# A change to a kernel

A Trainium2 kernel in Tile for eight cores. Each change is traced through the code before it is run; then its result is given, and at the end why.

## The inputs

From the reference program:

~~~python
kernel_name = 'mk_metaformer_d1_conv_nchw1024_r2_adc235'
~~~

The reference program's inputs, by name, type and shape, before any split over the cores:

~~~text
x: bfloat16 [4, 512, 24, 24]
L0_conv_global_token: bfloat16 [1, 1, 128]
L0_conv_in_proj_w: bfloat16 [512, 128]
L0_conv_conv_w: bfloat16 [256, 4]
L0_conv_conv_b: bfloat16 [256]
L0_conv_x_proj_w: bfloat16 [40, 256]
L0_conv_dt_proj_w: bfloat16 [256, 8]
L0_conv_dt_proj_b: bfloat16 [256]
L0_conv_A_log: bfloat16 [256, 16]
L0_conv_D: bfloat16 [256]
L0_conv_out_proj_w: bfloat16 [128, 256]
L0_ffn_memory_tokens: bfloat16 [256, 128, 512]
L0_ffn_memory_router: bfloat16 [512, 256]
~~~

## The kernel

This version passes the check below.

~~~python
import numpy as np
import concourse.bass as bass
from concourse import mybir
DT = mybir.dt
ACT = mybir.ActivationFunctionType
OP = mybir.AluOpType
F32, BF, F16, U32, I32 = DT.float32, DT.bfloat16, DT.float16, DT.uint32, DT.int32
UNITS = [384, 480, 480, 480, 480]
CHUNKS = [(0, 0, 384), (1, 0, 480), (2, 0, 480), (3, 0, 480), (4, 0, 288), (4, 288, 192)]
NST = 16
HW = 576
LOOK = 10
DVE_HC = set(range(92, 96))
LAG = 5
def input_shard_spec():
    batch = ("core_a", "core_b")
    return {
        "x": (batch, None, None, None),
        "L0_conv_dt_proj_w": ("hbm", None),
        "L0_conv_dt_proj_b": ("hbm",),
        "L0_conv_A_log": ("hbm", None),
        "L0_conv_D": ("hbm",),
        "L0_conv_out_proj_w": (None, "hbm"),
    }
def kernel(tc, ins, outs):
    nc = tc.nc
    x = ins["x"]
    out = outs[0]
    NU, NCH = len(UNITS), len(CHUNKS)
    ut0 = [sum(UNITS[:i]) for i in range(NU)]
    uhw0 = [t // 4 for t in ut0]
    unhw = [t // 4 for t in UNITS]
    cL = [c[2] for c in CHUNKS]
    nhw = [c // 4 for c in cL]
    hw0 = [sum(nhw[:i]) for i in range(NCH)]
    n8 = [n // 8 for n in nhw]
    groups = [list(range(8))]
    from contextlib import ExitStack
    es = ExitStack()
    with es:
        def sb(name, bufs=1):
            return es.enter_context(tc.tile_pool(name=name, bufs=bufs))
        cst = sb("cst")
        wk2 = sb("wk2", 2)
        wk3 = sb("wk3", 3)
        wk4 = sb("wk4", 4)
        wdA = sb("wdA", LOOK + 2)
        whc = sb("whc", LAG + 3)
        ps = es.enter_context(tc.tile_pool(name="ps", bufs=1, space=bass.MemoryType.PSUM))
        psd = es.enter_context(tc.tile_pool(name="psd", bufs=3, space=bass.MemoryType.PSUM))
        def misc(shape, name):
            return ps.tile(shape, F32, name=name, tag="misc", bufs=4)
        def py_tile(shape):
            return ps.tile(shape, F32, name="py", tag="py", bufs=1)
        rcv0 = cst.tile([128, 8, 4], F32, name="rcv0")
        snd1 = [cst.tile([128, 8, 4 * n8[i]], BF, name=f"snd1_{i}") for i in range(NCH)]
        rcv1 = [cst.tile([128, 8, 4 * n8[i]], BF, name=f"rcv1_{i}") for i in range(NCH)]
        res = [cst.tile([128, 16, nhw[i]], BF, name=f"res_{i}") for i in range(NCH)]
        snd2 = [cst.tile([128, 16, n8[i]], BF, name=f"snd2_{i}") for i in range(NCH)]
        rcv3 = cst.tile([128, 8, 256], BF, name="rcv3")
        cdram = [nc.dram_tensor(f"c_scr{i}", [NST, UNITS[i]], BF) for i in range(NU)]
        shared = [rcv0[:], rcv3[:]] + [t[:] for t in rcv1] + [t[:] for t in res]
        cc = es.enter_context(tc.collective(replica_groups=groups, shared_outs=shared, sems=2 + 2 * NCH))
        s_e0, s_e3 = cc.sems[0], cc.sems[1]
        s_e1 = cc.sems[2:2 + NCH]
        s_e2 = cc.sems[2 + NCH:2 + 2 * NCH]
        es.enter_context(tc.manual_schedule())
        xv = x[0].rearrange("(c r) h w -> c r (h w)", r=4)
        xt = cst.tile([128, 4, HW], BF, name="xt")
        alog = cst.tile([128, NST], BF, name="alog")
        nc.scalar.dma_start(out=alog[:], in_=ins["L0_conv_A_log"][:, :])
        nc.sync.dma_start(out=xt[:, :, 0:unhw[0]], in_=xv[:, :, 0:unhw[0]])
        w_all = cst.tile([128, 4, 128], BF, name="w_all")
        nc.sync.dma_start(out=w_all[:], in_=ins["L0_conv_in_proj_w"][:, :].rearrange("(b e) d -> e b d", b=4))
        cw_all = cst.tile([128, 2, 4], BF, name="cw_all")
        nc.sync.dma_start(out=cw_all[:], in_=ins["L0_conv_conv_w"][:, :].rearrange("(b e) k -> e b k", b=2))
        cb_all = cst.tile([128, 2, 1], BF, name="cb_all")
        nc.sync.dma_start(out=cb_all[:], in_=ins["L0_conv_conv_b"][:].rearrange("(b e o) -> e b o", b=2, o=1))
        tok = cst.tile([128, 1], BF, name="tok")
        nc.sync.dma_start(out=tok[:], in_=ins["L0_conv_global_token"][0].rearrange("o d -> d o"))
        xw_all = cst.tile([40, 2, 128], BF, name="xw_all")
        nc.sync.dma_start(out=xw_all[:], in_=ins["L0_conv_x_proj_w"][:, :].rearrange("j (b e) -> j b e", b=2))
        dtw = cst.tile([128, 8], BF, name="dtw")
        nc.sync.dma_start(out=dtw[:], in_=ins["L0_conv_dt_proj_w"][:, :])
        dtb = cst.tile([128, 1], BF, name="dtb")
        nc.sync.dma_start(out=dtb[:], in_=ins["L0_conv_dt_proj_b"][:].unsqueeze(1))
        nc.sync.dma_start(out=xt[:, :, unhw[0]:HW], in_=xv[:, :, unhw[0]:HW])
        dD = cst.tile([128, 1], BF, name="dD")
        nc.sync.dma_start(out=dD[:], in_=ins["L0_conv_D"][:].unsqueeze(1))
        wo = cst.tile([128, 128], BF, name="wo")
        nc.sync.dma_start(out=wo[:], in_=ins["L0_conv_out_proj_w"][:, :])
        mk = np.ones((8, 128, 2), np.float32)
        for s in range(8):
            for ci in range(2):
                for j in range(n8[ci]):
                    if 1 <= hw0[ci] + s * n8[ci] + j <= 128:
                        mk[s, [b * n8[ci] + j for b in range(4)], ci] = 0.0
        rtr = cst.tile([128, 4, 256], BF, name="rtr")
        nc.sync.dma_start(out=rtr[:], in_=ins["L0_ffn_memory_router"][:, :].rearrange("(c r) m -> c r m", r=4))
        pid = nc.sync.partition_id()
        r64 = nc.sync.snap((pid % 2) * 64)
        lnmask = cst.tile([128, 2], F32, name="lnmask")
        nc.sync.dma_start(out=lnmask[:], in_=nc.inline_tensor(mk, "k_mk")[bass.ds(pid, 1)].rearrange("o k c -> (o k) c"))
        ident = cst.tile([128, 128], BF, name="ident")
        nc.gpsimd.memset(ident[:], 1.0)
        nc.gpsimd.affine_select(
            out=ident[:], in_=ident[:], pattern=[[-1, 128]], compare_op=OP.is_equal, fill=0.0, base=0, channel_multiplier=1
        )
        cM1 = cst.tile([128, 128], F16, name="cM1")
        nc.vector.memset(cM1[:], -1.0 / 512)
        cM1w = cst.tile([128, 512], F16, name="cM1w")
        nc.vector.memset(cM1w[:], 0.0)
        ones512 = cst.tile([128, 1], BF, name="ones512")
        nc.vector.memset(ones512[:], 1.0 / 512)
        vpid = nc.vector.partition_id()
        vhalf = nc.vector.snap(vpid % 2)
        vother = nc.vector.snap((vpid + 1) % 2)
        vbatch = nc.vector.snap(vpid // 2)
        xn = cst.tile([128, 4 + 2304], F16, name="xn")
        nc.vector.memset(xn[:, 0:3], 0.0)
        hst = cst.tile([128, NST, 480], BF, name="hst")
        uT = [cst.tile([128, 2, 514], F16, name=f"u{k}") for k in range(3)]
        dtuT = [cst.tile([128, 514], BF, name=f"dtu{k}") for k in range(2)]
        pads = [cst.tile([128, 4, 4, 128], BF, name=f"pad{k}") for k in range(2)]
        nc.gpsimd.memset(pads[0][:], 0.0)
        for t_ in uT:
            nc.gpsimd.memset(t_[:, :, 480:514], 0.0)
        for t_ in dtuT:
            nc.gpsimd.memset(t_[:, 480:514], 0.0)
        cM0 = cst.tile([128, 128], F16, name="cM0")
        nc.vector.tensor_scalar(out=cM0[:], in0=ident[:], scalar1=-1.0 / 512, scalar2=None, op0=OP.add)
        id16 = cst.tile([128, 128], F32, name="id16")
        nc.vector.tensor_scalar(out=id16[:], in0=ident[:], scalar1=1.0 / 16, scalar2=None, op0=OP.mult)
        halfid = cst.tile([128, 128], BF, name="halfid")
        nc.vector.tensor_scalar(out=halfid[:], in0=ident[:], scalar1=0.5, scalar2=None, op0=OP.mult)
        mask64 = cst.tile([128, 64], BF, name="mask64")
        nc.vector.tensor_tensor(mask64[:], ident[:, 0:64], ident[:, 64:128], op=OP.add)
        m32 = cst.tile([128, 32], BF, name="m32")
        nc.vector.tensor_tensor(m32[:], mask64[:, 0:32], mask64[:, 32:64], op=OP.add)
        mask32 = cst.tile([128, 32, 16], BF, name="mask32")
        nc.vector.tensor_copy(mask32[:], m32[:].unsqueeze(2).to_broadcast([128, 32, 16]))
        nc.gpsimd.memset(pads[1][:], 0.0)
        onesf = cst.tile([128, 128], F32, name="onesf")
        nc.gpsimd.memset(onesf[:], 1.0 / 512)
        one1 = cst.tile([1, 64], F32, name="one1")
        nc.gpsimd.memset(one1[:], 1.0)
        warm = cst.tile([128, 1], F32, name="warm")
        nc.scalar.activation(warm[:], ones512[:], ACT.Exp)
        ex0 = cst.tile([128, NST], F32, name="ex0")
        nc.scalar.activation(ex0[:], alog[:], ACT.Exp)
        nc.scalar.activation(warm[:], ones512[:], ACT.Silu)
        def spin(k):
            pw = misc([128, 512], "spin")
            for _ in range(k):
                nc.tensor.matmul(pw[:], cM1[:], cM1w[:], start=True, stop=True)
        st = {}
        epsT = cst.tile([128, 2], F32, name="epsT")
        nc.gpsimd.memset(epsT[:, 0:1], 1e-6)
        nc.gpsimd.memset(epsT[:, 1:2], 1e-5)
        def rsqrt16_pool(v, c, n, nm):
            a = wk3.tile([n, 1], F32, name=f"a_{nm}")
            y = wk3.tile([n, 3], F32, name=f"y_{nm}")
            b = wk3.tile([n, 2], F32, name=f"b_{nm}")
            nc.scalar.activation(a[:], v, ACT.Identity, bias=epsT[0:n, c:c + 1])
            yield 2
            nc.gpsimd.tensor_scalar(
                out=y[:, 0:1].bitcast(I32), in0=a[:].bitcast(I32), scalar1=-0.5, scalar2=float(0x5F3759DF), op0=OP.mult, op1=OP.add
            )
            yield 1
            for k, c_ in ((0, 3.0), (1, 12.0)):
                nc.gpsimd.tensor_scalar(out=b[:, k:k + 1], in0=y[:, k:k + 1], scalar1=y[:, k:k + 1], scalar2=a[:], op0=OP.mult, op1=OP.mult)
                yield 1
                nc.gpsimd.tensor_scalar(
                    out=y[:, k + 1:k + 2], in0=b[:, k:k + 1], scalar1=c_, scalar2=y[:, k:k + 1], op0=OP.subtract, op1=OP.mult
                )
                yield 1
            return y[:, 2:3]
        def rsqrt16(v, eps, n, nm):
            a = wk3.tile([n, 1], F32, name=f"a_{nm}")
            y = wk3.tile([n, 3], F32, name=f"y_{nm}")
            b = wk3.tile([n, 2], F32, name=f"b_{nm}")
            nc.vector.tensor_scalar(out=a[:], in0=v, scalar1=eps, scalar2=None, op0=OP.add)
            yield 1
            nc.vector.tensor_scalar(
                out=y[:, 0:1].bitcast(I32), in0=a[:].bitcast(I32), scalar1=-0.5, scalar2=float(0x5F3759DF), op0=OP.mult, op1=OP.add
            )
            for k, c in ((0, 3.0), (1, 12.0)):
                yield 1
                nc.vector.scalar_tensor_tensor(out=b[:, k:k + 1], in0=y[:, k:k + 1], scalar=a[:], in1=y[:, k:k + 1], op0=OP.mult, op1=OP.mult)
                yield 1
                nc.vector.scalar_tensor_tensor(out=y[:, k + 1:k + 2], in0=b[:, k:k + 1], scalar=c, in1=y[:, k:k + 1], op0=OP.subtract, op1=OP.mult)
            return y[:, 2:3]
        def ln_in(j):
            n, h0_ = unhw[j], uhw0[j]
            pc = misc([128, 4, n], "pc")
            for r in range(4):
                for q in range(4):
                    nc.tensor.matmul(pc[:, r, :], (cM0 if q == r else cM1)[:], xt[:, q, h0_:h0_ + n], start=(q == 0), stop=(q == 3))
            yield 1
            sq = wk2.tile([128, 4, n], BF, name="sq")
            nc.scalar.activation(sq[:], pc[:], ACT.Square)
            yield 1
            pv = misc([128, 1 + n], "pv")
            for r in range(4):
                nc.tensor.matmul(pv[0:n, 0:1], sq[:, r, :], ones512[:], start=(r == 0), stop=(r == 3))
            yield 1 if j > 1 else 2
            if j < 2:
                y = yield from rsqrt16(pv[0:n, 0:1], 1e-6, n, "in")
                yield 1
            else:
                y = yield from rsqrt16_pool(pv[0:n, 0:1], 0, n, "in")
            nc.tensor.matmul(pv[:, 1:1 + n], y.to_broadcast([n, 128]), id16[0:n, 0:n], start=True, stop=True)
            yield 1
            rsb = wk2.tile([128, n], F32, name="rsb")
            nc.scalar.activation(rsb[:], pv[:, 1:1 + n], ACT.Copy)
            yield 2
            xo = xn[:, 4 + ut0[j]:4 + ut0[j] + UNITS[j]].rearrange("p (h q w s) -> p q s h w", q=2, w=24, s=2)
            pcv = pc[:].rearrange("p (q s) (h w) -> p q s h w", q=2, w=24)
            rsv = rsb[:].rearrange("p (h w) -> p h w", w=24)
            for q in range(2):
                for s in range(2):
                    nc.vector.tensor_tensor(xo[:, q, s], pcv[:, q, s], rsv, op=OP.mult)
        def in_proj(j):
            L = UNITS[j]
            o = 1 if j == 0 else 0
            lo = 0 if j == 0 else ut0[j] + 1
            Lc = L + o
            u = uT[j % 3]
            st[j] = dict(u=u, o=o, Lc=Lc)
            for b in range(2):
                pu = misc([128, Lc], "pu")
                for k in range(4):
                    nc.tensor.matmul(pu[:], wk[:, b, k, :], xn[:, lo + k:lo + k + Lc], start=(k == 0), stop=(k == 3))
                yield 1
                nc.scalar.activation(u[:, b, 0:Lc], pu[:], ACT.Silu, bias=cbf[:, b:b + 1])
        def z_of(j):
            L = UNITS[j]
            pz = misc([128, L], "pz")
            nc.tensor.matmul(pz[:], wzT[:], xn[:, 4 + ut0[j]:4 + ut0[j] + L], start=True, stop=True)
            yield 1
            g = wk3.tile([128, L], BF, name="g")
            nc.scalar.activation(g[:], pz[:], ACT.Silu)
            st[j]["g"] = g
        def dt_of(j):
            u, Lc = st[j]["u"], st[j]["Lc"]
            pd = misc([128, Lc], "pd")
            for b in range(2):
                nc.tensor.matmul(pd[:], wdt[:, b, :], u[:, b, 0:Lc], start=(b == 0), stop=(b == 1))
            yield 1
            dtt = wk4.tile([128, Lc], F32, name="dtt")
            nc.scalar.activation(dtt[:], pd[:], ACT.Softplus, bias=dtbf[:])
            st[j]["dt"] = dtt
        def c_of(j, eng):
            L, u, o = UNITS[j], st[j]["u"], st[j]["o"]
            pC = misc([16, L], "pC")
            for b in range(2):
                nc.tensor.matmul(pC[:], xwT[:, b, 24:40], u[:, b, o:o + L], start=(b == 0), stop=(b == 1))
            yield 1
            cs_ = wk2.tile([16, L], BF, name="c_sb")
            if eng is nc.vector:
                eng.tensor_copy(cs_[:], pC[:])
            else:
                eng.activation(cs_[:], pC[:], ACT.Copy)
            nc.sync.dma_start(out=cdram[j][:, :], in_=cs_[:])
            crep = wk2.tile([128, NST, L], BF, name="crep")
            for k in range(4):
                nc.sync.dma_start(
                    out=crep[:, 4 * k:4 * k + 4, :].rearrange("p n t -> p (n t)"),
                    in_=cdram[j][4 * k:4 * k + 4, :].rearrange("n t -> (n t)").unsqueeze(0).to_broadcast([128, 4 * L]),
                )
            st[j]["crep"] = crep
        def b_of(j, eng):
            L, u, o = UNITS[j], st[j]["u"], st[j]["o"]
            nb = (L + 127) // 128
            pB = misc([128, nb, 16], "pB")
            for k in range(nb):
                cs = slice(o + 128 * k, o + 128 * k + 128)
                for b in range(2):
                    nc.tensor.matmul(pB[:, k, :], u[:, b, cs], xwT[:, b, 8:24], start=(b == 0), stop=(b == 1))
            yield 1
            bT = wk2.tile([128, nb, 16], BF, name="bT")
            if eng is nc.vector:
                eng.tensor_copy(bT[:], pB[:])
            else:
                eng.activation(bT[:], pB[:], ACT.Copy)
            yield 2
            Bd = wk2.tile([128, nb, 32, 16], BF, name="Bd")
            st[j]["Bd"] = Bd
            for k in range(0, nb, 2):
                kk = min(2, nb - k)
                nc.vector.tensor_tensor(
                    Bd[:, k:k + kk],
                    mask32[:].unsqueeze(1).to_broadcast([128, kk, 32, 16]),
                    bT[:, k:k + kk, :].unsqueeze(2).to_broadcast([128, kk, 32, 16]),
                    op=OP.mult,
                )
                yield 1
        def dtu_of(j, eng):
            L, u, o, Lc, dtt = UNITS[j], st[j]["u"], st[j]["o"], st[j]["Lc"], st[j]["dt"]
            nb = (L + 127) // 128
            dtu = dtuT[j % 2]
            eng.tensor_tensor(dtu[:, 0:Lc], dtt[:], u[:, 0, 0:Lc], op=OP.mult)
            yield 2
            pad = pads[j % 2]
            halves = (nc.vector, nc.scalar) if j == 0 else (nc.scalar,)
            pTs = []
            for e_ in halves:
                pT = misc([128, nb, 128], "pT")
                for k in range(nb):
                    nc.tensor.matmul(pT[:, k, :], dtu[:, o + 128 * k:o + 128 * k + 128], ident[:], start=True, stop=True)
                pTs.append(pT)
            yield 1
            for a in range(4):
                rows = slice(32 * a, 32 * a + 32)
                e_, pT = halves[a % len(halves)], pTs[a % len(halves)]
                if e_ is nc.scalar:
                    nc.scalar.activation(pad[rows, 0:nb, a, :], pT[rows], ACT.Copy)
                else:
                    e_.tensor_copy(pad[rows, 0:nb, a, :], pT[rows])
            st[j]["pad"] = pad
        dAs, pbs, hcs = {}, {}, {}
        def decay(g):
            i, n = divmod(g, NST)
            j, off, L = CHUNKS[i]
            o = st[j]["o"] + off
            dA = wdA.tile([128, L], F32, name="dA")
            nc.scalar.activation(dA[:], st[j]["dt"][:, o:o + L], ACT.Exp, scale=Aneg[:, n:n + 1])
            dAs[g] = dA
        def inject(g):
            i, n = divmod(g, NST)
            j, off, L = CHUNKS[i]
            pb = psd.tile([128, L], F32, name="pb")
            pad, Bd = st[j]["pad"], st[j]["Bd"]
            for q in range(L // 32):
                k, a = divmod(q + off // 32, 4)
                nc.tensor.matmul(pb[:, 32 * q:32 * q + 32], pad[:, k, a, :], Bd[:, k, :, n], start=True, stop=True)
            pbs[g] = pb
        def scan(g):
            i, n = divmod(g, NST)
            j, off, L = CHUNKS[i]
            h = hst[:, n, 0:L]
            nc.vector.tensor_tensor_scan(h, dAs.pop(g)[:], pbs.pop(g)[:], st["h"][n], op0=OP.mult, op1=OP.add)
            st["h"][n] = hst[:, n, L - 1:L]
            hc = whc.tile([128, L], BF, name="hc")
            eng = nc.vector if g in DVE_HC else nc.gpsimd
            eng.tensor_tensor(hc[:], h, st[j]["crep"][:, n, off:off + L], op=OP.mult)
            hcs[g] = hc
        def readout(g):
            i, n = divmod(g, NST)
            j, off, L = CHUNKS[i]
            if n == 0:
                st["py", i] = py_tile([128, L])
                o = st[j]["o"] + off
                nc.tensor.matmul(st["py", i][:], diagD[:], st[j]["u"][:, 0, o:o + L], start=True, stop=False)
            nc.tensor.matmul(st["py", i][:], ident[:], hcs.pop(g)[:], start=False, stop=(n == NST - 1))
        def finish_chunk(i):
            j, off, L = CHUNKS[i]
            n = nhw[i]
            yg = wk2.tile([128, L], BF, name="yg")
            nc.vector.tensor_tensor(yg[:], st["py", i][:], st[j]["g"][:, off:off + L], op=OP.mult)
            yield 1
            po = misc([128, 4, n], "po")
            ygv = yg[:].rearrange("p (h q w s) -> p q s h w", q=2, w=24, s=2)
            for r in range(4):
                nc.tensor.matmul(po[:, r, :], woT[:], ygv[:, r // 2, r % 2], start=True, stop=False)
                nc.tensor.matmul(po[:, r, :], halfid[:], xt[:, r, hw0[i]:hw0[i] + n], start=False, stop=True)
            yield 1
            pov = po[:].rearrange("p r (s j) -> p s r j", s=8)
            nc.scalar.activation(snd1[i][:].rearrange("p s (r j) -> p s r j", r=4), pov, ACT.Copy)
            yield 1
            inc = cc.remote_dma_broadcast_einops(rcv1[i][:], snd1[i][:], remote_sem=s_e1[i], rearrange="R p S f -> S p R f")
            if i == 0:
                e0 = cst.tile([128, 4], F32, name="e0")
                nc.vector.tensor_copy(e0[:], po[:, :, 0])
                yield 1
                inc0 = cc.remote_dma_broadcast_einops(rcv0[:], e0[:], remote_sem=s_e0, repeat="R p f -> S p R f")
            if i == NCH - 2:
                yield 3
            yield 2
            cc.wait_inc(s_e1[i], inc, acquire=[rcv1[i][:]])
            if i == 0:
                cc.wait_inc(s_e0, inc0, acquire=[rcv0[:]])
            m = n8[i]
            k = 4 * m
            last = i == NCH - 1
            rv = rcv1[i][:].rearrange("p (b e) f -> p b e f", e=2)
            if last:
                t = wk2.tile([128, 4, k], BF, name="t2")
                nc.vector.tensor_tensor(t[:], rv[:, :, 0], rv[:, :, 1], op=OP.add)
            def centered():
                pc = misc([128, 4, 4, m], "pc2")
                for r in range(4):
                    for q in range(4):
                        for e in range(2):
                            nc.tensor.matmul(
                                pc[:, r], (cM0 if q == r else cM1)[:], rv[:, :, e, q * m:(q + 1) * m],
                                start=(q == 0 and e == 0), stop=(q == 3 and e == 1),
                            )
                return pc[:].rearrange("p r b j -> p r (b j)")
            pc = centered()
            yield 1
            sq = wk2.tile([128, 4, k], BF, name="sq2")
            nc.scalar.activation(sq[:], pc, ACT.Square)
            yield 1
            pv = misc([128, 1 + k], "pv2")
            for r in range(4):
                nc.tensor.matmul(pv[0:k, 0:1], sq[:, r], ones512[:], start=(r == 0), stop=(r == 3))
            yield 1
            if last:
                y = yield from rsqrt16(pv[0:k, 0:1], 1e-5, k, "out")
            else:
                y = yield from rsqrt16_pool(pv[0:k, 0:1], 1, k, "out")
            if i < 2:
                ym = wk2.tile([k, 1], F32, name="ym")
                nc.gpsimd.tensor_tensor(ym[:], y, lnmask[0:k, i:i + 1], op=OP.mult)
                y = ym[:]
                yield 1
            if not last:
                pc = centered()
            nc.tensor.matmul(pv[:, 1:1 + k], y.to_broadcast([k, 128]), id16[0:k, 0:k], start=True, stop=True)
            yield 1
            rs = wk2.tile([128, k], F32, name="rsb2")
            nc.scalar.activation(rs[:], pv[:, 1:1 + k], ACT.Copy)
            yield 2
            ln = wk2.tile([128, 4, 4, m], BF, name="ln2")
            nc.vector.tensor_tensor(
                ln[:].rearrange("p r b j -> p r (b j)"),
                pc,
                rs[:].unsqueeze(1).to_broadcast([128, 4, k]),
                op=OP.mult,
            )
            yield 1
            lnv = ln[:].rearrange("p r b j -> p b r j")
            if last:
                tv = t[:].rearrange("p b (r j) -> p b r j", r=4)
                nc.vector.tensor_tensor(snd2[i][:].rearrange("p (b r) j -> p b r j", r=4), lnv, tv, op=OP.add)
            else:
                pS = misc([128, 4, 4 * m], "pS")
                nc.tensor.matmul(pS[:], ident[:], rv[:, :, 0], start=True, stop=False)
                nc.tensor.matmul(pS[:], ident[:], rv[:, :, 1], start=False, stop=False)
                nc.tensor.matmul(pS[:].rearrange("p b (r j) -> p b r j", r=4), ident[:], lnv, start=False, stop=True)
                yield 1
                nc.scalar.activation(snd2[i][:].rearrange("p (b r) j -> p b (r j)", r=4), pS[:], ACT.Copy)
                yield 1
            inc = 0
            for q in range(2):
                a = slice(8 * q, 8 * q + 8)
                inc += cc.remote_dma_broadcast_einops(
                    res[i][:, a, :].rearrange("p a (s j) -> p a s j", s=8), snd2[i][:, a, :], remote_sem=s_e2[i],
                    repeat="R p a j -> S p a R j",
                )
            yield 4
            cc.wait_inc(s_e2[i], inc, acquire=[res[i][:]])
            if i >= 2:
                yield from store(i)
        ov = out.rearrange("b (c r) h w -> c b r (h w)", r=4)
        def store_one(i, b):
            (nc.scalar if i == NCH - 1 and b % 2 else nc.sync).dma_start(
                out=ov[:, b, :, hw0[i]:hw0[i] + nhw[i]], in_=res[i][:, 4 * b:4 * b + 4, :]
            )
        def store(i):
            for b in range(4):
                store_one(i, b)
            yield 0
        def router():
            own = rcv0[:].rearrange("p (b e) r -> p b e r", e=2)[:, bass.ds(vbatch, 1)]
            t0 = cst.tile([128, 4], F32, name="t0")
            nc.vector.tensor_tensor(t0[:], own[:, 0, 0], own[:, 0, 1], op=OP.add)
            yield 1
            pm = misc([128, 4], "pm")
            nc.tensor.matmul(pm[:, 0:4], onesf[:], t0[:], start=True, stop=True)
            yield 4
            mean = cst.tile([128, 1], F32, name="mean")
            nc.vector.reduce_sum(mean[:], pm[:], axis=mybir.AxisListType.X)
            yield 1
            xc = cst.tile([128, 4], F32, name="xc0")
            nc.vector.tensor_scalar(out=xc[:], in0=t0[:], scalar1=mean[:], scalar2=None, op0=OP.subtract)
            yield 1
            sq = cst.tile([128, 4], F32, name="sq0")
            nc.vector.tensor_tensor(sq[:], xc[:], xc[:], op=OP.mult)
            yield 1
            pv = misc([128, 4], "pv0")
            nc.tensor.matmul(pv[:], onesf[:], sq[:], start=True, stop=True)
            yield 4
            var = cst.tile([128, 1], F32, name="var0")
            nc.vector.reduce_sum(var[:], pv[:], axis=mybir.AxisListType.X)
            yield 1
            rstd = yield from rsqrt16_pool(var[:], 1, 128, "r")
            x0 = cst.tile([128, 4], F32, name="x0")
            nc.vector.tensor_scalar(out=x0[:], in0=xc[:], scalar1=rstd, scalar2=1.0 / 16, op0=OP.mult, op1=OP.mult)
            yield 1
            xh = cst.tile([128, 4], BF, name="xh")
            nc.vector.tensor_copy(xh[:], x0[:])
            yield 1
            xl = cst.tile([128, 4], BF, name="xl")
            nc.vector.tensor_tensor(xl[:], x0[:], xh[:], op=OP.subtract)
            yield 1
            psc = misc([1, 256], "psc")
            k = 0
            for v in (xh, xl):
                for r in range(4):
                    nc.tensor.matmul(psc[:], v[:, r:r + 1], rtr[:, r, :], start=(k == 0), stop=(k == 7))
                    k += 1
            yield 4
            sc = cst.tile([1, 256], F32, name="sc")
            nc.vector.tensor_copy(sc[:], psc[:])
            yield 1
            top = cst.tile([1, 8], F32, name="top")
            idx = cst.tile([1, 8], U32, name="idx")
            nc.vector.max(top[:], sc[:])
            yield 1
            nc.vector.max_index(idx[:], top[:], sc[:])
            yield 1
            mem = cst.tile([128, 4, 512], BF, name="mem")
            mt = ins["L0_ffn_memory_tokens"]
            for k in range(8):
                v = nc.sync.value_load(idx[0:1, k:k + 1], min_val=0, max_val=255)
                nc.sync.dma_start(
                    out=mem[64 * (k % 2):64 * (k % 2) + 64, k // 2, :],
                    in_=mt[bass.ds(v, 1), bass.ds(r64, 64), :].rearrange("o t d -> (o t) d"),
                )
            st["mem"] = mem
            nm = cst.tile([1, 1], F32, name="nm")
            nc.vector.tensor_scalar(out=nm[:], in0=top[:, 0:1], scalar1=-1.0, scalar2=None, op0=OP.mult)
            yield 1
            ex = cst.tile([1, 8], F32, name="ex")
            nc.scalar.activation(ex[:], top[:], ACT.Exp, bias=nm[:])
            yield 2
            sm = cst.tile([1, 1], F32, name="sm")
            nc.vector.reduce_sum(sm[:], ex[:], axis=mybir.AxisListType.X)
            yield 1
            rc = cst.tile([1, 1], F32, name="rc")
            nc.vector.reciprocal(rc[:], sm[:])
            yield 1
            wts = cst.tile([1, 2, 4], F32, name="wts")
            nc.vector.tensor_scalar(
                out=wts[:].rearrange("p e k -> p k e"), in0=ex[:].rearrange("p (k e) -> p k e", e=2), scalar1=rc[:], scalar2=None, op0=OP.mult
            )
            yield 1
            pw = misc([128, 4], "pwt")
            nc.tensor.matmul(pw[0:64, :], one1[:], wts[:, 0, :], start=True, stop=True)
            nc.tensor.matmul(pw[64:128, :], one1[:], wts[:, 1, :], start=True, stop=True)
            yield 4
            wcol = cst.tile([128, 4], F32, name="wcol")
            nc.vector.tensor_copy(wcol[:], pw[:])
            yield 1
            st["wcol"] = wcol
        def combine():
            mem, wcol = st["mem"], st["wcol"]
            wd = cst.tile([128, 4, 64], BF, name="wd")
            for k in range(4):
                nc.vector.tensor_scalar(out=wd[:, k, :], in0=mask64, scalar1=wcol[:, k:k + 1], scalar2=None, op0=OP.mult)
            yield 1
            pm = misc([128, 4, 64], "pmem")
            for r in range(4):
                for k in range(4):
                    nc.tensor.matmul(
                        pm[:, r, :], mem[:, k, :].rearrange("p (c r) -> p r c", r=4)[:, r], wd[:, k, :], start=(k == 0), stop=(k == 3)
                    )
            cm = cst.tile([128, 256], BF, name="cm")
            nc.scalar.activation(cm[:], pm[:].rearrange("p r t -> p (r t)"), ACT.Copy)
            yield 1
            inc = cc.remote_dma_broadcast_einops(rcv3[:], cm[:], remote_sem=s_e3, repeat="R p f -> S p R f")
            yield 6
            cc.wait_inc(s_e3, inc, acquire=[rcv3[:]])
            yield 1
            for i in range(2):
                yield from add_memory(i)
        def add_memory(i):
            lo, hi = max(1, hw0[i]), min(129, hw0[i] + nhw[i])
            for b in range(4):
                dst = res[i][:, 4 * b:4 * b + 4, lo - hw0[i]:hi - hw0[i]]
                pM = misc([128, 4, hi - lo], "pM")
                for e in range(2):
                    a, z = max(lo, 1 + 64 * e), min(hi, 65 + 64 * e)
                    if a >= z:
                        continue
                    src = rcv3[:, 2 * b + e, :].rearrange("p (r t) -> p r t", r=4)[:, :, a - 1 - 64 * e:z - 1 - 64 * e]
                    nc.tensor.matmul(pM[:, :, a - lo:z - lo], ident[:], dst[:, :, a - lo:z - lo], start=True, stop=False)
                    nc.tensor.matmul(pM[:, :, a - lo:z - lo], ident[:], src, start=False, stop=True)
                yield 1
                nc.scalar.activation(dst, pM[:], ACT.Copy)
                store_one(i, b)
                yield 1
        def run(gen):
            for _ in gen:
                pass
        def step(gen, k=1):
            for _ in range(k):
                next(gen, None)
        spin(5)
        ln0 = ln_in(0)
        step(ln0, 2)
        spin(1)
        step(ln0)
        cwf = cst.tile([128, 2, 4], F32, name="cwf")
        wp = cst.tile([128, 2, 128], BF, name="wp")
        cbf = cst.tile([128, 2], F32, name="cbf")
        xwp = cst.tile([40, 2, 128], BF, name="xwp")
        wz = cst.tile([128, 128], BF, name="wz")
        order = ((0, vhalf), (1, vother))
        for s, v in order:
            nc.vector.tensor_copy(cwf[:, s:s + 1, :], cw_all[:, bass.ds(v, 1), :])
        diag = cst.tile([128, 2, 4, 128], BF, name="diag")
        def cdiag(s, k):
            nc.vector.tensor_scalar(out=diag[:, s, k, :], in0=ident[:], scalar1=cwf[:, s, k:k + 1], scalar2=None, op0=OP.mult)
        nc.vector.tensor_copy(wp[:, 0:1, :], w_all[:, bass.ds(vhalf, 1), :])
        for k in range(4):
            cdiag(0, k)
        wk = cst.tile([128, 2, 4, 128], F16, name="wk")
        def fold(s):
            pw = misc([128, 512], "pw")
            nc.tensor.matmul(pw[:], wp[:, s, :], diag[:, s].rearrange("p k e -> p (k e)"), start=True, stop=True)
            nc.scalar.activation(wk[:, s].rearrange("p k e -> p (k e)"), pw[:], ACT.Copy)
        fold(0)
        nc.vector.tensor_copy(wp[:, 1:2, :], w_all[:, bass.ds(vother, 1), :])
        step(ln0)
        cdiag(1, 0)
        step(ln0)
        cdiag(1, 1)
        step(ln0)
        cdiag(1, 2)
        step(ln0)
        cdiag(1, 3)
        step(ln0)
        fold(1)
        for s, v in order:
            nc.vector.tensor_copy(cbf[:, s:s + 1].unsqueeze(2), cb_all[:, bass.ds(v, 1), :])
        step(ln0, 2)
        nc.vector.tensor_copy(xn[:, 3:4], tok[:])
        for s, v in order:
            nc.vector.tensor_copy(xwp[:, s:s + 1, :], xw_all[:, bass.ds(v, 1), :])
        px = misc([128, 512], "px")
        for s in range(2):
            nc.tensor.matmul(px[:, 40 * s:40 * s + 40], xwp[:, s, :], ident[0:40, 0:40], start=True, stop=True)
        nc.tensor.matmul(px[0:8, 128:256], dtw[:], ident[:], start=True, stop=True)
        spin(2)
        run(ln0)
        proj = in_proj(0)
        step(proj)
        xwT = cst.tile([128, 2, 40], BF, name="xwT")
        nc.vector.tensor_copy(xwT[:], px[:, 0:80].rearrange("p (a b) -> p a b", a=2))
        dtwT = cst.tile([8, 128], BF, name="dtwT")
        nc.vector.tensor_copy(dtwT[:], px[0:8, 128:256])
        pdw = misc([128, 512], "pdw")
        for s in range(2):
            nc.tensor.matmul(pdw[:, 128 * s:128 * s + 128], xwp[0:8, s, :], dtwT[:], start=True, stop=True)
        step(proj)
        wdt = cst.tile([128, 2, 128], F16, name="wdt")
        nc.vector.tensor_copy(wdt[:], pdw[:, 0:256].rearrange("p (a b) -> p a b", a=2))
        dtbf = cst.tile([128, 1], F32, name="dtbf")
        nc.vector.tensor_copy(dtbf[:], dtb[:])
        Aneg = cst.tile([128, NST], F32, name="Aneg")
        nc.vector.tensor_scalar(out=Aneg[:], in0=ex0[:], scalar1=-1.0, scalar2=None, op0=OP.mult)
        run(proj)
        nc.scalar.activation(warm[:], ones512[:], ACT.Softplus)
        run(dt_of(0))
        run(c_of(0, nc.vector))
        run(b_of(0, nc.vector))
        pg = misc([128, 16], "pg")
        for b in range(2):
            nc.tensor.matmul(
                pg[:], st[0]["u"][:, b, 0:1].to_broadcast([128, 128]), xwT[:, b, 8:24], start=(b == 0), stop=(b == 1)
            )
        nc.scalar.activation(warm[:], ones512[:], ACT.Exp)
        decay(0)
        run(dtu_of(0, nc.vector))
        dg = cst.tile([128, 1], F32, name="dg")
        nc.vector.tensor_copy(dg[:], dtuT[0][:, 0:1])
        h0 = cst.tile([128, 16], F32, name="h0")
        nc.vector.tensor_scalar(out=h0[:], in0=pg[:], scalar1=dg[:], scalar2=None, op0=OP.mult)
        st["h"] = [h0[:, n:n + 1] for n in range(NST)]
        ln1 = ln_in(1)
        Df = cst.tile([128, 1], F32, name="Df")
        diagD = cst.tile([128, 128], BF, name="diagD")
        wzT = cst.tile([128, 128], BF, name="wzT")
        woT = cst.tile([128, 128], BF, name="woT")
        def late_weights():
            nc.vector.tensor_copy(Df[:], dD[:])
            nc.vector.tensor_copy(wz[:].unsqueeze(1), w_all[:, bass.ds(vhalf + 2, 1), :])
            yield 1
            nc.vector.tensor_scalar(out=diagD[:], in0=ident[:], scalar1=Df[:], scalar2=None, op0=OP.mult)
            pt = misc([128, 512], "pt")
            nc.tensor.matmul(pt[:, 0:128], wz[:], ident[:], start=True, stop=True)
            nc.tensor.matmul(pt[:, 128:256], wo[:], ident[:], start=True, stop=True)
            yield 1
            nc.scalar.activation(wzT[:], pt[:, 0:128], ACT.Copy)
            nc.scalar.activation(woT[:], pt[:, 128:256], ACT.Copy)
        total = NST * NCH
        due = []
        def fast(gen, k):
            i = 0
            for d in gen:
                i += d
                if i >= k:
                    yield i // k
                    i %= k
        def at(g, gen):
            due.append([g, gen])
        def unit(j):
            st["hold"] = True
            yield from in_proj(j)
            if j == 1:
                yield from z_of(0)
            yield from z_of(j)
            yield from dt_of(j)
            st["hold"] = False
            at(g, b_of(j, nc.scalar))
            at(g, c_of(j, nc.scalar))
            at(g + 1, dtu_of(j, nc.gpsimd if j > 1 else nc.vector))
        at(0, late_weights())
        at(0, fast(ln1, 2))
        at(5, unit(1))
        for j in range(2, NU):
            b = NST * (j - 2)
            at(b + 6, ln_in(j))
            at(b + 21, unit(j))
        at(30, fast(router(), 3))
        at(54, combine())
        for i in range(NCH):
            at(NST * (i + 1) + LAG + 1, finish_chunk(i))
        nxt = 1
        def emit_decays(k):
            nonlocal nxt
            while k and nxt < total and nxt <= g + LOOK and not st.get("hold") and "dt" in st.get(CHUNKS[nxt // NST][0], {}):
                decay(nxt)
                nxt += 1
                k -= 1
        g = 0
        emit_decays(2)
        inject(0)
        inject(1)
        step(ln1, 3)
        while g < total + LAG or due:
            for d in list(due):
                while d[0] <= g:
                    k = next(d[1], None)
                    if k is None:
                        due.remove(d)
                        break
                    d[0] += k
            emit_decays(2)
            if g + 2 < total:
                inject(g + 2)
            if g < total:
                scan(g)
            if 0 <= g - LAG < total:
                readout(g - LAG)
            g += 1
~~~

## The check

Each version is built for the chip and then run in the instruction-level simulator with its race detector on. The run must end, and the outputs must be finite and agree with the reference within bounds. A version can fail by a data race, a semaphore race, a deadlock, NaN or inf, wrong values, a read of memory that it has not written, or a refusal by the build. The simulator fills memory that was never written with NaN and refuses most reads of bytes that still belong to an earlier tile. Tile gives a tile its slot at its first write; tiles of one tag take their slots in the order in which the code first writes them, while other ready work may be reordered; a deadlock over slots is found when the kernel is built. The race detector takes semaphore waits and drains, with what follows from them, as order. Queue order serves between TensorE's matmuls and transposes, except in the row-tile case below; on another engine it does not order a compute instruction's write after an earlier compute instruction's read, whatever the distance. It also counts as data races, when nothing orders them, two engines on one PSUM bank and 32-partition quadrant, reads included; two matmuls from different row tiles of one tiling mode into one bank and quadrant; and two Pool instructions in which different Q7 cores both read or both write the same 16 partitions, the cores being counted from each operand's start partition. A wait on an engine's compute instruction covers its earlier compute instructions. Most reads of SBUF or PSUM bytes last written under another tensor's name are refused, padding included.

## Change 1, to the kernel above

~~~diff
--- before.py
+++ after.py
@@ -173,7 +173,7 @@
                 nc.gpsimd.tensor_scalar(
                     out=y[:, k + 1:k + 2], in0=b[:, k:k + 1], scalar1=c_, scalar2=y[:, k:k + 1], op0=OP.subtract, op1=OP.mult
                 )
-                yield 1
+                yield 1 + k
             return y[:, 2:3]
         def rsqrt16(v, eps, n, nm):
             a = wk3.tile([n, 1], F32, name=f"a_{nm}")
@@ -376,7 +376,7 @@
                 inc0 = cc.remote_dma_broadcast_einops(rcv0[:], e0[:], remote_sem=s_e0, repeat="R p f -> S p R f")
             if i == NCH - 2:
                 yield 3
-            yield 2
+            yield 3
             cc.wait_inc(s_e1[i], inc, acquire=[rcv1[i][:]])
             if i == 0:
                 cc.wait_inc(s_e0, inc0, acquire=[rcv0[:]])
@@ -486,6 +486,7 @@
             nc.vector.reduce_sum(var[:], pv[:], axis=mybir.AxisListType.X)
             yield 1
             rstd = yield from rsqrt16_pool(var[:], 1, 128, "r")
+            yield 6
             x0 = cst.tile([128, 4], F32, name="x0")
             nc.vector.tensor_scalar(out=x0[:], in0=xc[:], scalar1=rstd, scalar2=1.0 / 16, op0=OP.mult, op1=OP.mult)
             yield 1
@@ -613,6 +614,7 @@
             nc.tensor.matmul(pw[:], wp[:, s, :], diag[:, s].rearrange("p k e -> p (k e)"), start=True, stop=True)
             nc.scalar.activation(wk[:, s].rearrange("p k e -> p (k e)"), pw[:], ACT.Copy)
         fold(0)
+        spin(2)
         nc.vector.tensor_copy(wp[:, 1:2, :], w_all[:, bass.ds(vother, 1), :])
         step(ln0)
         cdiag(1, 0)
@@ -656,15 +658,19 @@
         nc.scalar.activation(warm[:], ones512[:], ACT.Softplus)
         run(dt_of(0))
         run(c_of(0, nc.vector))
-        run(b_of(0, nc.vector))
+        bgen = b_of(0, nc.vector)
+        step(bgen, 2)
         pg = misc([128, 16], "pg")
         for b in range(2):
             nc.tensor.matmul(
                 pg[:], st[0]["u"][:, b, 0:1].to_broadcast([128, 128]), xwT[:, b, 8:24], start=(b == 0), stop=(b == 1)
             )
         nc.scalar.activation(warm[:], ones512[:], ACT.Exp)
+        dgen = dtu_of(0, nc.vector)
+        step(dgen, 2)
+        run(bgen)
+        run(dgen)
         decay(0)
-        run(dtu_of(0, nc.vector))
         dg = cst.tile([128, 1], F32, name="dg")
         nc.vector.tensor_copy(dg[:], dtuT[0][:, 0:1])
         h0 = cst.tile([128, 16], F32, name="h0")
@@ -709,12 +715,12 @@
             at(g, c_of(j, nc.scalar))
             at(g + 1, dtu_of(j, nc.gpsimd if j > 1 else nc.vector))
         at(0, late_weights())
-        at(0, fast(ln1, 2))
+        at(1, fast(ln1, 3))
         at(5, unit(1))
         for j in range(2, NU):
             b = NST * (j - 2)
-            at(b + 6, ln_in(j))
-            at(b + 21, unit(j))
+            at(b - 2 if j > 2 else 2, ln_in(j))
+            at(b + 17, unit(j))
         at(30, fast(router(), 3))
         at(54, combine())
         for i in range(NCH):
~~~

### Trace

1. Hunks in order.
 - `rsqrt16_pool`: `yield 1 + k` makes the last yield 2. No tile changes.
 - `finish_chunk`: `yield 3` before the waits on `s_e1[i]` and, for chunk 0, `s_e0`.
 - `router`: `yield 6` before `x0`.
 - `spin(2)` after `fold(0)`: one more `misc` tile.
 - Before the loop: `b_of(0)` and `dtu_of(0)` are interleaved around `pg`, and `decay(0)` moves after them. This touches `misc`, `Bd`, `pads[0]` and `dtuT[0]`.
 - `at(...)`: `ln1` becomes `fast(ln1, 3)` from g=1. `ln_in(2)` starts at 2, `ln_in(3)` at 14, `ln_in(4)` at 30. Units 2, 3, 4 start at 17, 33, 49.

2. Is `xn` of unit 1 written in code before `unit(1)` at g=5? After `step(ln1, 3)` the remaining yields are 1,1,1,1,1 (`rsqrt16`), 1, 1, 2. `fast` with k=3 takes three at g=1, three at g=2, and the 1 and the 2 at g=3. The `tensor_tensor` into `xo` is issued at g=4. Closed by that count.

3. `ln_in(2)`: pc at g=2, sq 3, pv 4, `a` 5, first estimate 7, then 8, 9, 10, 11 (yields 2), matmul 13, rsb 14, `xo` 16. `unit(2)` reads at 17. For j=3 and 4 the writes fall at 28 and 44, the reads at 33 and 49. `in_proj(j)` reads `xn` up to column `ut0+L+4` exclusive, where the next unit's writes begin, so an early `ln_in(j+1)` does not overlap it.

4. Do earlier units overwrite shared buffers that are still to be read?
 - Unit 2 writes `pads[0]` at g=25; the last inject of unit 0 is issued at g=13.
 - Unit 3 writes `pads[1]` at 41; inject(31) is at 29. Unit 4 writes `pads[0]` at 57; inject(47) is at 45.
 - `uT[0]` is rewritten at g=34; its last read, the `diagD` matmul of chunk 0, is at g=5. `uT[1]` is rewritten at 50; its last read is at 21.
 - `crep` has two slots: `crep(2)` at 22 follows scan(15), `crep(3)` at 38 follows scan(31), `crep(4)` at 54 follows scan(47).
 - `Bd` and `g` clear.
 Are the results ready? inject(16) is at g=14; unit 1's second `Bd` block and its pad copy are issued at 14, and `due` runs before `inject`. inject(64) at 62 has its pad at 57. Closed.

5. Decays: the first 13 are issued by g=4. The hold of g=5 to 9 consumes up to scan(9), so `dAs.pop(g)` finds its tile. The later holds are no longer and start up to ten ahead. At most 11 `dA` are live out of `LOOK + 2` = 12.

6. Preamble. `step(bgen, 2)` issues pB and bT, so pB is finished. Then `pg`, then `step(dgen, 2)` writes dtu and two pT: three `misc` live. `run(bgen)` fills `Bd`, `run(dgen)` fills `pads[0]`, and `decay(0)` comes after. `inject(0)` follows all of these, as do `dg` and `h0`. The new `spin(2)` adds a tile to pc, pv and pw: four, which fits `bufs=4`. Its operands `cM1`, `cM1w` are set earlier.

7. Router. inc0 is sent at g=26, and the wait with `acquire=[rcv0[:]]` moves to 29; the router starts at 30. Running `fast(..., 3)`: t0 and pm at 30, mean 31, xc, sq, pv 32 (skip to 34), var and `a` 34, pool steps 35 and 36, the new yield at 37 (skip to 39), x0..xl 39, psc 40, sc 41, mem DMAs 42, pwt 44, wcol 45, `st["wcol"]` 46. `combine` reads it at 54. Closed.

8. Chunk 1: yg 38, po 39, snd1 40, sent 41, wait 44, y2 53, centered 56, pS 60, `res` sent 62, waited at 66. `combine` waits for `rcv3` at 62, `add_memory(0)` runs 63 to 70 and `add_memory(1)` starts at 71, after 66. Chunk 0's `res` is waited at 51. The later waits keep their order.

9. Do `misc` slots run out? At 24: pc(3), pv(3), po(0), pT(2), four. At 32: pc(4) until 44, pv(4) until 42, router pv0 until 34, finish(0) pv2 until 42: four. At 33 `unit(3)` asks for a fifth, pu. Is it a cycle? The slot comes from `reduce_sum(var...)` on VectorE at g=34. That needs pv0's matmul at 32, and scans up to 33 need inject(33), issued at 31. Nothing on that path needs pu, so the matmul only waits.

10. At 40, psc is asked while pc(4), pv(4), pv2(0) and po(1) live. po(1) is released by ScalarE's snd1 copy, issued at 40 after psc in code, needing only the po matmuls of 39. Decays ahead of it on ScalarE need old scans, whose injects precede psc. Then pT(3) at 40 waits for `sc` at 41: VectorE ahead of it has `Bd(3)` and scan(40), whose inject was at 38, so it gets there. Then finish(0)'s second `centered()` at 41 waits for pT(3)'s pad copy at 41, which needs only pT. At 42 both pv tiles go. No cycle.

11. Such a wait on a release written later in code is needed already by `py` with `bufs=1`: readout(16) at 21 asks before yg(0) at 22. Does new work put a cycle there? VectorE ahead of yg at 22, 38, 54, 70, 86 must not need TensorE work issued after that readout. At 38 the router is between 37 and 39; at 54 `combine` puts `wd` ahead, which needs wcol of 45. At the others nothing new is on VectorE. Closed.

12. Later `misc` counts: g=56 pv(1), centered(1), po(2), pT(4), four; g=71 pM, pv(2), centered(2), po(3), four; from 76 at most three. `hc` has at most six live of eight at 33 and 40, so Pool does not stall either.

13. Races: every changed access goes through tiles whose dependencies are tracked in the order of the code, and the remote semaphores keep one send group and one wait each. No new operand lies on a forbidden memory; the Trainium skill bars GpSimd from PSUM, and the pool chain still takes `a` from a ScalarE copy into SBUF.

14. Weighing: the riskiest new accesses are pu of unit 3 at 33 and the psc, pT, centered sequence at 40 and 41, which want a fifth bank. They are closed by `var`, snd1, `sc` and the pad copy, none of which needs the blocked matmul. The residual risk is a slot deadlock. The forecast is a pass.

Verdict before the run: it passes the check (chance of passing: 83 in 100).

### Result

The version passed the check.

## Why change 1 passed

A near version read memory that it had not written, or went out of bounds:

~~~text
concourse.bass_interp.WorkerFailure: Worker process crashed during simulation: 1 (exit code 1), 2 (exit code 1), 3 (exit code 1), 4 (exit code 1), 5 (exit code 1), 6 (exit code 1), 7 (exit code 1), 8 (exit code 1)
Worker 1 raised RuntimeError: Attempt to read data for sbuf tensor xn_189 (id: 49) accessed memory that's partially uninitialized
(The other workers' errors are in this exception's `raised`, and on stderr.)
~~~

From that version to this one:

~~~diff
--- before.py
+++ after.py
@@ -659,5 +659,6 @@
         run(dt_of(0))
         run(c_of(0, nc.vector))
-        run(b_of(0, nc.vector))
+        bgen = b_of(0, nc.vector)
+        step(bgen, 2)
         pg = misc([128, 16], "pg")
         for b in range(2):
@@ -666,6 +667,9 @@
             )
         nc.scalar.activation(warm[:], ones512[:], ACT.Exp)
+        dgen = dtu_of(0, nc.vector)
+        step(dgen, 2)
+        run(bgen)
+        run(dgen)
         decay(0)
-        run(dtu_of(0, nc.vector))
         dg = cst.tile([128, 1], F32, name="dg")
         nc.vector.tensor_copy(dg[:], dtuT[0][:, 0:1])
@@ -716,5 +720,5 @@
         for j in range(2, NU):
             b = NST * (j - 2)
-            at(b - 2 if j > 2 else 4, ln_in(j))
+            at(b - 2 if j > 2 else 2, ln_in(j))
             at(b + 17, unit(j))
         at(30, fast(router(), 3))
~~~

One of the tightest new places is the start of unit 2. `at(b + 17, unit(j))` makes `in_proj(2)` read `xn` at g=17: `lo` is 865, and the taps reach column 1347. Unit 1 fills `xn` only up to column 867. Columns 868 to 1347 come from the last lines of `ln_in(2)`, and they must come earlier in the code.

From its first step, `ln_in` for j > 1 passes yields of 1, 1, 1, 2, 1, 1, 1, 1, 2, 1, 2, so `xo` is written 14 steps after the start. The new `yield 1 + k` is one of those steps. With `at(b - 2 if j > 2 else 2, ln_in(j))` the write falls at g=16, one step before the read. Units 3 and 4 have more room: 28 against 33, and 44 against 49.

The near version started `ln_in(2)` at 4, so its write came at 18, after the read at 17. Its message, `xn_189` "partially uninitialized", fits: columns 865 to 867 were written, the rest not. The message names only the tensor, but the start of `ln_in(2)` is the only differing line that moves an access to `xn`, and `in_proj(2)` at g=17 is the first read of these columns. The preamble reordering in the near diff touches no `xn`.

The rule comes from the check and the message: a read placed in the code before the first write finds unwritten bytes.

On a chip. No chip run of this version is shown, and a pass in the simulator leaves that open.

The trace in hindsight. The forecast was right. Step 3 decided it: its count for `ln_in(2)`, "xo 16. `unit(2)` reads at 17", is exact, and the near version's start at 4 gives 18 by the same count. Step 14 ranked the `misc` slots as the main risk instead of that one-step margin, though step 3 had already closed it. The recounts agree: router `psc` at 40 and `wcol` at 45, pad copies at 25, 41 and 57, chunk 1's `res` wait at 66. The clean build settles the doubt of steps 9 and 10 over a fifth `misc` tile at 33, 40 and 41, and that of step 11 over `py`. None of the steps rested on left-out lines.

To carry over. When a hand-written schedule moves the start of a producer or a consumer, or lengthens a yield between them, add up the producer's yields to its last write and compare that step with the consumer's first read, unit by unit.
